# A change to a kernel

A Trainium2 kernel in raw Bass. Each change is traced through the code before it is run; then its result is given, and at the end why.

## The inputs

From the reference program:

~~~python
kernel_name = 'mk_perceiver_d2_seqx_r8_4fb63a'
~~~

The reference program's inputs, by name, type and shape:

~~~text
x: float32 [4, 128, 128]
ctx_1024: float32 [4, 2048, 128]
mask_BxS2_bk1: bool [4, 2048]
L0_xattn_Wq: float32 [128, 128]
L0_xattn_bq: float32 [128]
L0_xattn_Wk: float32 [128, 128]
L0_xattn_bk: float32 [128]
L0_xattn_Wv: float32 [128, 128]
L0_xattn_bv: float32 [128]
L0_xattn_Wo: float32 [128, 128]
L0_xattn_bo: float32 [128]
L0_attn_ln_w: float32 [128]
L0_attn_ln_b: float32 [128]
L0_attn_qkv_w: float32 [384, 128]
L0_attn_qkv_b: float32 [384]
L0_attn_out_w: float32 [128, 128]
L0_attn_out_b: float32 [128]
L0_ffn_wqkv: float32 [2, 128, 1536]
L0_ffn_q_scale: float32 [2, 64]
L0_ffn_k_scale: float32 [2, 64]
L0_ffn_wo: float32 [2, 512, 128]
L0_ffn_ln_g: float32 [2, 128]
L0_ffn_ln_b: float32 [2, 128]
L0_ffn_w1: float32 [2, 128, 682]
L0_ffn_b1: float32 [2, 682]
L0_ffn_w2: float32 [2, 341, 128]
L0_ffn_b2: float32 [2, 128]
L1_xattn_Wq: float32 [128, 128]
L1_xattn_bq: float32 [128]
L1_xattn_Wk: float32 [128, 128]
L1_xattn_bk: float32 [128]
L1_xattn_Wv: float32 [128, 128]
L1_xattn_bv: float32 [128]
L1_xattn_Wo: float32 [128, 128]
L1_xattn_bo: float32 [128]
L1_attn_W_spin: float32 [128, 128]
L1_attn_b_spin: float32 [128]
L1_attn_W_global: float32 [128, 128]
L1_attn_W_J: float32 [128, 128]
L1_attn_beta: float32 [1]
L1_ffn_gate_w: float32 [128, 8]
L1_ffn_sh_gate: float32 [128, 256]
L1_ffn_sh_up: float32 [128, 256]
L1_ffn_sh_down: float32 [256, 128]
L1_ffn_rt_gate: float32 [8, 128, 256]
L1_ffn_rt_up: float32 [8, 128, 256]
L1_ffn_rt_down: float32 [8, 256, 128]
~~~

## The kernel

This version passes the check below. Parts that the changes do not touch are left out, as marked.

~~~python
import concourse.bass as bass
from concourse import mybir
from contextlib import ExitStack
F32 = mybir.dt.float32
BF16 = mybir.dt.bfloat16
U8 = mybir.dt.uint8
ALU = mybir.AluOpType
ACT = mybir.ActivationFunctionType
AX = mybir.AxisListType
P = 128
B = 4
D = 128
H = 16
HD = D // H
CTX = 2048
TILES = CTX // P
PAIRS = H // 2
QUADS = H // 4
BANK = 512
CHUNKS = CTX // BANK
VW = HD + 1
STACK = 6 * HD
PART_K = (0, 0, 0, 1, 1, 2)
PART_Q = (0, 1, 2, 0, 1, 0)
MASK_ROW = 2 * STACK
KROWS_MAX = MASK_ROW + 1
KROWS_EXP = MASK_ROW + 4
MASKED = -1.0e25
SLOTS = QUADS * TILES
AHEAD = 24
MAX_PLAN = [0, 0, 0] + [2 if t in (4, 8, 12) else 1 for t in range(3, SLOTS)]
KEYS_MID_AT = (2, 4, 5, 7)
MAX_ROWS_AT = 12
FH = 8
FD = 64
INNER = FH * FD
HID = 341
HT = (128, 128, 85)
E = 8
EI = 256
def spread(ap, axis, n):
    shape = list(ap.shape)
    assert shape[axis] == 1
    shape[axis] = n
    return ap.broadcast_to(shape)
def perceiver(nc, a, out):
    ctx = ExitStack()
    with ctx:
        def sb(name, shape, dt=F32):
            return ctx.enter_context(nc.sbuf_tensor(name, shape, dt))
        sems, loads = {}, {}
        def sem(name):
            if name not in sems:
                sems[name] = ctx.enter_context(nc.semaphore(name))
            return sems[name]
        NORMS = ("xattn0", "a0", "a1", "f0", "g0", "g1", "xattn1", "s1", "m1")
        APART = {"norm_ready": ("f0",), "normT_psum": ("a0", "f0"), "normT_ready": ("a0", "f0")}
        def nth(signal, tag):
            return [t for t in NORMS if t not in APART.get(signal, ())].index(tag) + 1
# ... lines 60 to 64 left out
        k_part = [sb(f"k_part{i}", [P, CTX], BF16) for i in range(3)]
# ... lines 66 to 112 left out
        mask_bias = sb("mask_bias", [P, B * CTX // P], BF16)
# ... lines 114 to 127 left out
        HALF = PAIRS * CTX // 2
# ... lines 129 to 140 left out
        ps = ctx.enter_context(nc.psum_tensor("ps", [P, 8, BANK], F32))
        E0, OB, XB = 4, 6, 7
        k_dram = nc.dram_tensor("k_dram", (3, P, CTX), BF16, kind="Internal").ap()
        m_dram = nc.dram_tensor("m_dram", (B, CTX), BF16, kind="Internal").ap()
        q_dram = nc.dram_tensor("q_dram", (3, P, B * P), BF16, kind="Internal").ap()
        block = ctx.enter_context(nc.Block())
        def flat(ap):
            return ap.rearrange("p b q -> p (b q)")
# ... lines 149 to 211 left out
        MU = 2 * E + 2
# ... lines 213 to 243 left out
            def weigh(u):
                b, half = u // 2, u % 2
                pe.wait_ge(sem("a_exp_ready"), u + 1)
                if half == 0:
                    pe.wait_ge(sem("a_v_ready"), b + 2)
                    if b:
                        pe.wait_ge(sem("a_sums_ready"), b)
                for i in range(8):
                    h = 8 * half + i
                    last = pe.matmul(ps[32 * (h % 4):32 * (h % 4) + VW, OB, h // 4 * P:(h // 4 + 1) * P],
                                     a_v[:, b, h, :], a_probs[u % 2][:, i, :], start=True, stop=True)
                last.then_inc(sem("a_probs_used"), 1)
# ... lines 256 to 311 left out
            def weigh(b):
                pe.wait_ge(sem("f_probsTa_ready"), n + b + 1)
                pe.wait_ge(sem("f_probsTb_ready"), n + b + 1)
                if b:
                    pe.wait_ge(sem("f_oT_ready"), n + b)
                for h in range(FH):
                    last = pe.matmul(ps[FD * (h % 2):FD * (h % 2) + FD, OB, h // 2 * P:(h // 2 + 1) * P],
                                     f_v[b][:, h * FD:(h + 1) * FD], f_probsT[:, h, :], start=True, stop=True)
                last.then_inc(sem("f_o_psum"), 1)
# ... lines 321 to 432 left out
            def rows_from(bank):
                return ps[:, bank, :].rearrange("p (b q) -> p b q", b=B)
# ... lines 435 to 510 left out
            def rows_from(bank):
                return ps[:, bank, :].rearrange("p (b q) -> p b q", b=B)
# ... lines 513 to 539 left out
        def wide(v, n):
            return spread(v.rearrange("p (a b) -> p a b", b=1), 2, n)
# ... lines 542 to 753 left out
        def pool_middle1(pool, rstd_of):
            rstd_of("s1")
            rstd_of("m1")
        FREED_BY = {"T": "ctxT_ready", "K": "k_rest_ready", "V": "v_ready", "M": "max_taken"}
        @block.sync
        def _(sp):
            def load(dst, src, name):
                sp.dma_start(dst, src).then_inc(sem(name), 16)
                loads[name] = loads.get(name, 0) + 16
            def col(ap):
                return ap.rearrange("(p a) -> p a", a=1)
            def rows(ap):
                return spread(ap.rearrange("(a n) -> a n", a=1), 0, P)
            def load_context(b):
                src = a["ctx"][bass.ds(b, 1), :, :].rearrange("o (t p) d -> p (o t) d", p=P)
                for half in (slice(0, P // 2), slice(P // 2, P)):
                    sp.dma_start(ctx_in[half, :, :], src[half]).then_inc(sem("ctx_in_ready"), 16)
            def store_queries(l):
                if l:
                    sp.wait_ge(sem("qstack_ready"), 192)
                for i in range(3):
                    sp.wait_ge(sem(f"q_part{i}_ready"), l + 1)
                    sp.dma_start(q_dram[i], q_part[i][:, :]).then_inc(sem("q_stored"), 16)
            def stack_queries(l, par):
                if par == 0:
                    sp.wait_ge(sem("q_stored"), 48 * (l + 1))
                    sp.wait_ge(sem("qstack_cleared"), 2)
                for r in range(6):
                    lo = (2 * r + par) * HD
                    src = q_dram[PART_Q[r]].rearrange("(j e d) n -> e d j n", e=2, d=HD)[par]
                    sp.dma_start(qstack[lo:lo + HD, :, par, :, :].rearrange("d j b q -> d j (b q)"), src)\
                      .then_inc(sem("qstack_ready"), 16)
            def stack_rows(i, parity, lo, hi):
                for r in range(6):
                    if PART_K[r] == i:
                        dst = kstack[2 * HD * r:2 * HD * (r + 1), bass.ds(parity, 1), lo:hi, :]
                        src = k_dram[i][lo * 2 * HD:hi * 2 * HD].rearrange("(j p) n -> p j n", p=2 * HD)
                        sp.dma_start(dst.rearrange("p o j n -> p (o j) n"), src)\
                          .then_inc(sem("first_k_stacked" if hi == 2 else "kstack_ready"), 16)
            def stack_keys(n, parity):
                sp.wait_ge(sem("kstack_ready"), n * 96)
                for i in range(3):
                    per = (2, 4, 1)[i]
                    sp.wait_ge(sem(f"k_part{i}_ready"), n * per + per)
                    sp.dma_start(k_dram[i], k_part[i][:, :]).then_inc(sem("k_stored"), 16)
                    sp.wait_ge(sem("k_stored"), n * 48 + 16 * (i + 1))
                    stack_rows(i, parity, 0, PAIRS)
            def store_first_keys(i, group):
                sp.wait_ge(sem(f"k_part{i}_ready"), (2, 4, 1)[i])
                rows = (slice(0, 4 * HD), slice(4 * HD, P))[group]
                sp.dma_start(k_dram[i][rows], k_part[i][rows, :]).then_inc(sem(("first_k_stored", "k_stored")[group]), 16)
            def stack_first_keys(group):
                sp.wait_ge(sem(("first_k_stored", "k_stored")[group]), 48)
                for i in range(3):
                    stack_rows(i, 0, *((0, 2), (2, PAIRS))[group])
            def stack_mask(b, parity):
                src = spread(m_dram[bass.ds(b, 1), :].rearrange("o (a n) -> o a n", a=1), 1, PAIRS)
                dst = kstack[MASK_ROW:MASK_ROW + 1, bass.ds(parity, 1), :, :].rearrange("d o j n -> d (o j) n")
                sp.dma_start(dst, src).then_inc(sem("mask_stacked"), 16)
            def rows_under(parities):
                times = len(parities) * PAIRS * CTX // BANK
                src = spread(row_init[MASK_ROW:KROWS_EXP, :].rearrange("d (a n) -> d a n", a=1), 1, times)
                dst = kstack[MASK_ROW:KROWS_EXP, parities[0]:, :, :].rearrange("d o j (c n) -> d (o j c) n", n=BANK)
                sp.dma_start(dst, src).then_inc(sem("rows_stacked"), 16)
            def cross_weights(l):
                for n in ("k", "q", "v", "o"):
                    src = a[f"L{l}_xattn_b{n}"]
                    load(wx[l][n][:, :], a[f"L{l}_xattn_W{n}"], f"w_{n}{l}")
                    load(bx[l][n][:, :], col(src) if n in "qk" else rows(src), f"w_{n}{l}")
            def weights_after():
                cross_weights(1)
                load(wqkv0[:, :], a["L0_attn_qkv_wT"], "w_a0")
                load(bqkv0[:, :], rows(a["L0_attn_qkv_b"]), "w_a0")
                load(wout0[:, :], a["L0_attn_out_wT"], "w_a0")
                load(bout0[:, :], rows(a["L0_attn_out_b"]), "w_a0")
                load(lnw0[:, :], col(a["L0_attn_ln_w"]), "w_a0")
                load(lnb0[:, :], col(a["L0_attn_ln_b"]), "w_a0")
                load(headmask[:, :], a["c_headmask"], "w_a0")
                load(rot[:, :, :], a["c_rot"], "w_rot")
                for l in range(2):
                    for i, n in enumerate(("q", "k")):
                        s = a[f"L0_ffn_{n}_scale"][l]
                        load(rot_scale[:, l, 2 * i, :], rows(s), "w_rot")
                        load(rot_scale[:, l, 2 * i + 1, 0:32], rows(s[32:64]), "w_rot")
                        load(rot_scale[:, l, 2 * i + 1, 32:64], rows(s[0:32]), "w_rot")
                load(band[:, :], a["c_band"], "w_rot")
                load(shift[:, :], a["c_shift"], "w_f0")
                for l in range(2):
                    load(wqkvf[:, l, :], a["L0_ffn_wqkv"][l], "w_f0")
                    load(wof[:, l, :, :], a["L0_ffn_wo"][l].rearrange("(t p) n -> p t n", p=P), "w_f0")
                    load(w1f[:, l, :], a["L0_ffn_w1"][l], "w_f0")
                    load(w2f[:, l, 0:2, :], a["L0_ffn_w2"][l, 0:2 * P, :].rearrange("(t p) n -> p t n", p=P), "w_f0")
                    load(w2f[0:HT[2], l, 2, :], a["L0_ffn_w2"][l, 2 * P:HID, :], "w_f0")
                    load(lgf[:, l:l + 1], col(a["L0_ffn_ln_g"][l]), "w_f0")
                    load(lbf[:, l:l + 1], col(a["L0_ffn_ln_b"][l]), "w_f0")
                    load(b2f[:, l, :], rows(a["L0_ffn_b2"][l]), "w_f0")
                    for ag in range(2):
                        for m in range(3):
                            lo = ag * HID + m * P
                            load(b1f[0:HT[m], l, ag, m:m + 1], col(a["L0_ffn_b1"][l, lo:lo + HT[m]]), "w_f0")
                load(wspin[:, :], a["L1_attn_W_spinT"], "w_a1")
                load(bspin_col[:, :], col(a["L1_attn_b_spin"]), "w_a1")
                load(bspin_row[:, :], rows(a["L1_attn_b_spin"]), "w_a1")
                load(wglob[:, :], a["L1_attn_W_globalT"], "w_a1")
                load(wj[:, :], a["L1_attn_W_JT"], "w_a1")
                load(beta[:, :], rows(a["L1_attn_beta"]), "w_a1")
                load(wgate[:, :], a["L1_ffn_gate_w"], "w_m1")
                load(erank[:, :, :], spread(a["c_erank"].rearrange("(a b) e -> a b e", a=1), 0, P), "w_m1")
# ... lines 862 to 865 left out
            load(mask_u8[:, :], a["mask"].rearrange("(p f) -> p f", p=P), "mask_loaded")
            sp.wait_ge(sem("row_init_ready"), 2)
            rows_under((0, 1))
            for l in range(2):
                n0 = B * l
                if l:
                    sp.wait_ge(sem("q_part2_ready"), 2)
                    rows_under((1,))
                store_queries(l)
                if l == 0:
                    store_first_keys(0, 0)
                stack_queries(l, 0)
                if l == 0:
                    store_first_keys(1, 0)
                    store_first_keys(2, 0)
                stack_queries(l, 1)
                if l:
                    sp.wait_ge(sem("rows_stacked"), 32)
                if l == 0:
                    stack_first_keys(0)
                    for i in range(3):
                        store_first_keys(i, 1)
                    stack_first_keys(1)
                with sp.Fori(0, B - 1) as b:
                    sp.wait_ge(sem("ctxT_psum"), b * 2 + (2 * n0 + 2))
                    load_context(b + 1)
                    nxt_parity = sp.snap((b + 1) % 2)
                    if l:
                        sp.wait_ge(sem("k_part0_ready"), b * 2 + (2 * n0 + 4))
                        stack_mask(b + 1, nxt_parity)
                    stack_keys(b + (n0 + 1), nxt_parity)
                if l == 0:
                    sp.wait_ge(sem("ctxT_psum"), 2 * B)
                    load_context(0)
                    sp.wait_ge(sem("mask_bias_ready"), 1)
                    sp.dma_start(m_dram.rearrange("b (p f) -> (b p) f", p=P // B), mask_bias[:, :])\
                      .then_inc(sem("mask_stored"), 16)
                    weights_after()
                    sp.wait_ge(sem("k_part0_ready"), 2 * B + 2)
                    sp.wait_ge(sem("mask_stored"), 16)
                    stack_mask(0, 0)
                    stack_keys(B, 0)
            sp.wait_ge(sem("v_psum"), 4 * B)
            load(gate_up[:, 0, :, :], a["L1_ffn_rt_gate"].rearrange("e k n -> k e n"), "w_e")
            load(gate_up[:, 1, :, :], a["L1_ffn_rt_up"].rearrange("e k n -> k e n"), "w_e")
# ... lines 911 to 918 left out
        def _(pe):
            def transposes(src, bank, ready, count, name):
                pe.wait_ge(sem(ready), count)
                for b in range(B):
                    last = pe.transpose(ps[:, bank, b * P:(b + 1) * P], src[:, b, :], ident[:, :])
                last.then_inc(sem(name), 1)
# ... lines 925 to 928 left out
            def transpose_context(n, prev):
                for u in range(2):
                    bank = free_pair(prev)
                    if u == 0:
                        pe.wait_ge(sem("ctx_in_ready"), n * 32 + 32)
                    for t in range(8):
                        last = pe.transpose(ps[:, bank + t // 4, (t % 4) * P:(t % 4 + 1) * P],
                                            ctx_in[:, 8 * u + t, :], ident[:, :])
                    last.then_inc(sem("ctxT_psum"), 1)
                    prev.append([("T", n * 2 + (u + 1))])
            def project_keys(l, n, prev):
                for u in range(2):
                    bank = free_pair(prev)
                    pe.wait_ge(sem("ctxT_ready"), n * 2 + (u + 1))
                    for c in range(2):
                        lo = (2 * u + c) * BANK
                        last = pe.matmul(ps[:, bank + c, :], wx[l]["k"][:, :], ctxT[:, lo:lo + BANK],
                                         start=True, stop=True)
                    last.then_inc(sem("k_psum"), 1)
                    prev.append([("K", n * 2 + (u + 1))])
            def project_values(l, n, prev, halves=(0, 1)):
                for u in halves:
                    bank = free_pair(prev)
                    for t in range(8):
                        tile = 8 * u + t
                        last = pe.matmul(ps[:, bank + t // 4, (t % 4) * P:(t % 4 + 1) * P],
                                         ctxT[:, tile * P:(tile + 1) * P], wx[l]["v"][:, :], start=True, stop=True)
                    last.then_inc(sem("v_psum"), 1)
                    prev.append([("V", n * 2 + (u + 1))])
            def max_chunk(n, b, parity, j, c, prev, first=False):
                i, k = c // 4, c % 4
                if c % 2 == 0:
                    free_pair(prev)
                bank = 2 * (len(prev) % 2) + c % 2
                if j == 0 and c == 0 and not first:
                    pe.wait_ge(sem("kstack_ready"), n * 96 + 96)
                pair, half = 2 * j + i // 2, i % 2
                last = pe.matmul(ps[:, bank, :], qstack[0:KROWS_MAX, pair, half, b, :],
                                 kstack[0:KROWS_MAX, parity, pair, k * BANK:(k + 1) * BANK], start=True, stop=True)
                if c % 2:
                    last.then_inc(sem("max_psum"), 1)
                    prev.append([("M", n * 32 + (8 * j + c // 2 + 1))])
            def max_rows(n, j, first=False):
                pe.wait_ge(sem("neg_split_ready"), n * 4 + (j + 1))
                if first:
                    pe.wait_ge(sem("consts_ready"), 1)
                for i in range(4):
                    last = pe.matmul(ps[MASK_ROW:KROWS_EXP, XB, i * P:(i + 1) * P], neg_split[:, i, :], ident_bf[:, :],
                                     start=True, stop=True)
                last.then_inc(sem("max_rows_psum"), 1)
            def weigh(n, s):
                j, t = s // TILES, s % TILES
                pe.wait_ge(sem("exp_ready"), n * 64 + (s + 1))
                if t == 0 and j >= 1:
                    pe.wait_ge(sem("sums_ready"), n * 4 + j)
                for i in range(4):
                    last = pe.matmul(ps[32 * i:32 * i + VW, OB, 0:P], vones[:, t, 4 * j + i, :],
                                     probs[:, s % 4, i, :], start=(t == 0), stop=(t == TILES - 1))
                last.then_inc(sem("probs_used"), 1)
            def transpose_sums(n, j):
                pe.wait_ge(sem("sums_ready"), n * 4 + (j + 1))
                pe.transpose(ps[:, XB, 0:P], sums[:, :], ident[:, :]).then_inc(sem("sumsT_psum"), 1)
            def second_pass(l, n, b, parity, nxt, prev):
                g = AHEAD
                for s in range(SLOTS):
                    j, t = s // TILES, s % TILES
                    if t == 0:
                        pe.wait_ge(sem("max_rows_ready"), n * 4 + (j + 1))
                    if s >= 2:
                        pe.wait_ge(sem("exp_ready"), n * 64 + (s - 1))
                    for p in range(2):
                        pair = 2 * j + p
                        last = pe.matmul(ps[:, E0 + s % 2, p * 2 * P:(p + 1) * 2 * P],
                                         kstack[0:KROWS_EXP, parity, pair, t * P:(t + 1) * P],
                                         qstack[0:KROWS_EXP, pair, :, b, :], start=True, stop=True)
                    last.then_inc(sem("scores_psum"), 1)
                    for _ in range(MAX_PLAN[s]):
                        if g < SLOTS:
                            max_chunk(n, b, parity, g // 16, g % 16, prev)
                        elif nxt is not None and g < SLOTS + AHEAD:
                            if l and g == SLOTS:
                                pe.wait_ge(sem("mask_stacked"), b * 16 + 32)
                            max_chunk(*nxt, g // 16 - QUADS, g % 16, prev)
                        g += 1
                    if s == 1:
                        pe.wait_ge(sem("v_ready"), n * 2 + 2)
                    if s >= 1:
                        weigh(n, s - 1)
                    if t == 3 and j >= 1:
                        transpose_sums(n, j - 1)
                    if t == MAX_ROWS_AT:
                        if j < QUADS - 1:
                            max_rows(n, j + 1)
                        elif nxt is not None:
                            max_rows(nxt[0], 0)
            def end_pass(l, n, nxt, prev):
                if nxt is not None:
                    project_values(l, nxt[0], prev, (0,))
                weigh(n, SLOTS - 1)
                if nxt is not None:
                    project_values(l, nxt[0], prev, (1,))
                else:
                    pe.wait_ge(sem("attended"), n * 4 + (QUADS - 1))
                transpose_sums(n, QUADS - 1)
            def project_out(l):
                transposes(attn_tok, XB, "attended", 16 * (l + 1), "attnT_psum")
                pe.wait_ge(sem(f"w_o{l}"), loads[f"w_o{l}"])
                pe.wait_ge(sem("attnT_ready"), l + 1)
                for b in range(B):
                    last = pe.matmul(ps[:, OB, b * P:(b + 1) * P], xnT[:, b, :], wx[l]["o"][:, :], start=True, stop=True)
                last.then_inc(sem("xo_psum"), 1)
            def cross_attention(l):
                n0 = B * l
                prev = [[], []]
                if l == 0:
                    transpose_context(n0, prev)
                if l:
                    pe.wait_ge(sem("w_v1"), loads["w_v1"])
                    project_values(l, n0, prev)
                transposes(xn, XB, "norm_ready", nth("norm_ready", f"xattn{l}"), "normT_psum")
                pe.wait_ge(sem("normT_ready"), nth("normT_ready", f"xattn{l}"))
                pe.wait_ge(sem(f"w_q{l}"), loads[f"w_q{l}"])
                pe.matmul(ps[:, OB, :], wx[l]["q"][:, :], xnT[:, :, :].rearrange("p b q -> p (b q)"),
                          start=True, stop=True).then_inc(sem("q_psum"), 1)
                if l == 0:
                    pe.wait_ge(sem("w_k0"), loads["w_k0"])
                    project_keys(l, n0, prev)
                    pe.wait_ge(sem("w_v0"), loads["w_v0"])
                    project_values(l, n0, prev)
                    pe.wait_ge(sem("first_k_stacked"), 96)
                    pe.wait_ge(sem("qstack_cleared"), 2)
                pe.wait_ge(sem("qstack_ready"), 192 * (l + 1))
                pe.wait_ge(sem("rows_stacked"), 16 * (l + 1))
                if l:
                    pe.wait_ge(sem("mask_stacked"), 16)
                for g in range(AHEAD):
                    if l == 0 and g == 16:
                        pe.wait_ge(sem("kstack_ready"), 96)
                    max_chunk(n0, 0, 0, g // 16, g % 16, prev, first=(l == 0))
                    if g == 19:
                        max_rows(n0, 0, first=(l == 0))
                def before(n):
                    return [[("V", n * 2 + 1), ("M", n * 32 + (AHEAD // 2 - 1))],
                            [("V", n * 2 + 2), ("M", n * 32 + AHEAD // 2)]]
                with pe.Fori(0, B - 1) as b:
                    n = b + n0
                    parity, nxt_parity, nb = pe.snap(b % 2), pe.snap((b + 1) % 2), pe.snap(b + 1)
                    prev = before(n)
                    transpose_context(n + 1, prev)
                    project_keys(l, n + 1, prev)
                    nxt = (n + 1, nb, nxt_parity)
                    second_pass(l, n, b, parity, nxt, prev)
                    end_pass(l, n, nxt, prev)
                    assert len(prev) % 2 == 0
                n, b, parity = n0 + B - 1, B - 1, (B - 1) % 2
                prev = before(n)
                if l == 0:
                    pe.wait_ge(sem("w_k1"), loads["w_k1"])
                    transpose_context(n + 1, prev)
                    project_keys(1, n + 1, prev)
                second_pass(l, n, b, parity, None, prev)
                end_pass(l, n, None, prev)
                project_out(l)
            pe.wait_ge(sem("w_base"), loads["w_base"])
            cross_attention(0)
# ... lines 1094 to 1097 left out
        def _(act):
            def copy(dst, src):
                return act.activation(dst, src, ACT.Copy)
            def context_rows(n, first=False):
                for u in range(2):
                    act.wait_ge(sem("ctxT_psum"), n * 2 + (u + 1))
                    if u == 0 and not first:
                        act.wait_ge(sem("v_psum"), n * 2)
                    copy(ctxT[:, u * 2 * BANK:(u + 1) * 2 * BANK],
                         ps[:, 2 * u:2 * u + 2, :].rearrange("p a c -> p (a c)")).then_inc(sem("ctxT_ready"), 1)
            def keys_high(l, n, first=False):
                for u in range(2):
                    act.wait_ge(sem("k_psum"), n * 2 + (u + 1))
                    if u == 0 and not first:
                        act.wait_ge(sem("k_stored"), n * 48)
                    act.activation(k_part[0][:, u * 2 * BANK:(u + 1) * 2 * BANK],
                                   ps[:, 2 * u:2 * u + 2, :].rearrange("p a c -> p (a c)"),
                                   ACT.Identity, bias=bx[l]["k"][:, :]).then_inc(sem("k_part0_ready"), 1)
            def keys_mid(n, c):
                act.wait_ge(sem("k_rest_ready"), n * 2 + (c // 2 + 1))
                cols = slice(c * BANK, (c + 1) * BANK)
                copy(k_part[1][:, cols], k_rest[:, cols]).then_inc(sem("k_part1_ready"), 1)
            def take_max_rows(n, b, j):
                act.wait_ge(sem("max_rows_psum"), n * 4 + (j + 1))
                for p in range(2):
                    last = copy(qstack[MASK_ROW:KROWS_EXP, 2 * j + p, :, b, :],
                                ps[MASK_ROW:KROWS_EXP, XB, p * 2 * P:(p + 1) * 2 * P]
                                .rearrange("r (h q) -> r h q", h=2))
                last.then_inc(sem("max_rows_ready"), 1)
            def take_sums(n, j):
                act.wait_ge(sem("probs_used"), n * 64 + 16 * (j + 1))
                copy(sums[:, :], ps[:, OB, 0:P]).then_inc(sem("sums_ready"), 1)
            def second_pass(n, b, nxt, nxt_keys):
                for s in range(SLOTS):
                    j, t = s // TILES, s % TILES
                    act.wait_ge(sem("scores_psum"), n * 64 + (s + 1))
                    if s >= 4:
                        act.wait_ge(sem("probs_used"), n * 64 + (s - 3))
                    act.activation(probs[:, s % 4, :, :], ps[:, E0 + s % 2, :]
                                   .rearrange("p (i q) -> p i q", i=4), ACT.Exp, scale=HD ** -0.5)\
                       .then_inc(sem("exp_ready"), 1)
                    if t == 0 and j >= 1:
                        take_sums(n, j - 1)
                    if t == MAX_ROWS_AT:
                        if j < QUADS - 1:
                            take_max_rows(n, b, j + 1)
                        elif nxt is not None:
                            take_max_rows(*nxt, 0)
                    if nxt_keys is not None and s in KEYS_MID_AT:
                        keys_mid(nxt_keys, KEYS_MID_AT.index(s))
                take_sums(n, QUADS - 1)
            def norm_rows(tag):
                act.wait_ge(sem("normT_psum"), nth("normT_psum", tag))
                copy(xnT[:, :, :], ps[:, XB, :].rearrange("p (b q) -> p b q", b=B)).then_inc(sem("normT_ready"), 1)
            def cross_attention(l):
                n0 = B * l
                if l == 0:
                    context_rows(n0, first=True)
                norm_rows(f"xattn{l}")
                if l == 0:
                    act.wait_ge(sem("w_k0"), loads["w_k0"])
                    keys_high(l, n0, first=True)
                    for c in range(CHUNKS):
                        keys_mid(n0, c)
                take_max_rows(n0, 0, 0)
                with act.Fori(0, B - 1) as b:
                    n, nb = b + n0, act.snap(b + 1)
                    context_rows(n + 1)
                    keys_high(l, n + 1)
                    second_pass(n, b, (n + 1, nb), n + 1)
                n, b = n0 + B - 1, B - 1
                if l == 0:
                    context_rows(n + 1)
                    act.wait_ge(sem("w_k1"), loads["w_k1"])
                    keys_high(1, n + 1)
                second_pass(n, b, None, n + 1 if l == 0 else None)
                act.wait_ge(sem("attnT_psum"), l + 1)
                copy(xnT[:, :, :], ps[:, XB, :].rearrange("p (b q) -> p b q", b=B)).then_inc(sem("attnT_ready"), 1)
            act.wait_ge(sem("psum_cleared"), 1)
# ... lines 1177 to 1181 left out
        def _(dve):
            chain = [0]
            def link(ins):
                chain[0] += 1
                ins.then_inc(sem("dve_chain"), 1)
                dve.wait_ge(sem("dve_chain"), chain[0])
            def norm(src, dst, tag, link=link):
                for b in range(B):
# ... lines 1190 to 1200 left out
                return last
            def values(l, n):
                for u in range(2):
                    dve.wait_ge(sem("v_psum"), n * 2 + (u + 1))
                    for c in range(2):
                        bias = spread(bx[l]["v"][:, :].rearrange("p (a n) -> p a n", a=1), 1, 4)
                        last = dve.tensor_tensor(
                            vones[:, 8 * u + 4 * c:8 * u + 4 * c + 4, :, 0:HD],
                            ps[:, 2 * u + c, :].rearrange("p (t h d) -> p t h d", t=4, h=H),
                            bias.rearrange("p t (h d) -> p t h d", h=H), ALU.add)
                    last.then_inc(sem("v_ready"), 1)
            def keys_rest(l, n, first=False):
                for u in range(2):
                    dve.wait_ge(sem("k_part0_ready"), n * 2 + (u + 1))
                    if u == 0 and not first:
                        dve.wait_ge(sem("k_part2_ready"), n)
                    cols = slice(u * 2 * BANK, (u + 1) * 2 * BANK)
                    dve.scalar_tensor_tensor(k_rest[:, cols], ps[:, 2 * u:2 * u + 2, :].rearrange("p a c -> p (a c)"),
                                             bx[l]["k"][:, :], k_part[0][:, cols], ALU.add, ALU.subtract)\
                       .then_inc(sem("k_rest_ready"), 1)
            def take_max(n, j, m):
                dve.wait_ge(sem("max_psum"), n * 32 + (8 * j + m + 1))
                bank = 2 * (m % 2)
                dve.reduce_max(max_part[:, m // 2, m % 2:m % 2 + 1],
                               ps[:, bank:bank + 2, :].rearrange("p a c -> p (a c)"), axis=AX.X)\
                   .then_inc(sem("max_taken"), 1)
# ... lines 1227 to 1236 left out
            def attend(n, b, j, link):
                dve.wait_ge(sem("sumsT_psum"), n * 4 + (j + 1))
                sumsT = ps[:, XB, 0:P].rearrange("p (i w) -> p i w", i=4)
                link(dve.reciprocal(rden[:, :], sumsT[:, :, HD]))
                dst = attn_tok[:, b, 4 * HD * j:4 * HD * (j + 1)].rearrange("p (i d) -> p i d", i=4)
                weight = spread(rden[:, :].rearrange("p (i a) -> p i a", a=1), 2, HD)
                dve.tensor_tensor(dst, sumsT[:, :, 0:HD], weight, ALU.mult).then_inc(sem("attended"), 1)
            LINKS = 4 * QUADS + QUADS
            def second_pass(n, b, n_next, link):
                for m in range(AHEAD // 2, (AHEAD + SLOTS) // 2):
                    j = m // 8
                    if m >= AHEAD // 2 + 8 and m % 8 == 6:
                        attend(n, b, j - 2, link)
                    at = (n, j) if j < QUADS else (n_next, j - QUADS) if n_next is not None else None
                    if at is not None:
                        take_max(*at, m % 8)
                        if m % 8 == 7:
                            split_max(*at, link)
            def cross_attention(l):
# ... lines 1256 to 1267 left out
                dve.tensor_tensor(q_part[2][:, :], q_rest[1], q_part[1][:, :], ALU.subtract)\
                   .then_inc(sem("q_part2_ready"), 1)
                if l == 0:
                    dve.wait_ge(sem("w_k0"), loads["w_k0"])
# ... lines 1272 to 1275 left out
                        dve.wait_ge(sem("k_part1_ready"), 2 * u + 2)
                        last = dve.tensor_tensor(k_part[2][:, cols], k_rest[:, cols], k_part[1][:, cols], ALU.subtract)
                    last.then_inc(sem("k_part2_ready"), 1)
                dve.wait_ge(sem(f"w_v{l}"), loads[f"w_v{l}"])
                values(l, n0)
                for m in range(AHEAD // 2):
                    take_max(n0, m // 8, m % 8)
                    if m == 7:
                        split_max(n0, 0, link, first=(l == 0))
                start = chain[0]
                if l == 0:
                    dve.wait_ge(sem("mask_loaded"), loads["mask_loaded"])
                    dve.tensor_scalar(mask_bias[:, :], mask_u8[:, :], 1.0, -MASKED, ALU.subtract, ALU.mult)\
                       .then_inc(sem("mask_bias_ready"), 1)
                with dve.Fori(0, B - 1) as b:
                    within = [0]
                    def link_b(ins):
                        within[0] += 1
                        ins.then_inc(sem("dve_chain"), 1)
                        dve.wait_ge(sem("dve_chain"), b * LINKS + (start + within[0]))
                    keys_rest(l, b + (n0 + 1))
                    second_pass(b + n0, b, b + (n0 + 1), link_b)
                    values(l, b + (n0 + 1))
                    attend(b + n0, b, QUADS - 1, link_b)
                    assert within[0] == LINKS, within
                chain[0] += (B - 1) * LINKS
                if l == 0:
                    dve.wait_ge(sem("w_k1"), loads["w_k1"])
                    keys_rest(1, n0 + B)
                second_pass(n0 + B - 1, B - 1, None, link)
                attend(n0 + B - 1, B - 1, QUADS - 1, link)
                dve.wait_ge(sem(f"w_o{l}"), loads[f"w_o{l}"])
                dve.wait_ge(sem("xo_psum"), l + 1)
                bias = spread(bx[l]["o"][:, :].rearrange("p (a n) -> p a n", a=1), 1, B)
# ... lines 1310 to 1324 left out
        def _(pool):
            def alone(ins, name, count):
                ins.then_inc(sem(name), 1)
                pool.wait_ge(sem(name), count)
            def rstd_of(tag):
                pool.wait_ge(sem("norm_var"), nth("norm_var", tag))
                alone(pool.tensor_tensor(rstd[:, :], veps[:, :], half_neg[:, :], ALU.pow),
                      "norm_rstd", nth("norm_rstd", tag))
            def split_keys(n):
                pool.wait_ge(sem("k_stored"), n * 48)
                pool.wait_ge(sem("k_part1_ready"), n * 4 + 4)
                alone(pool.tensor_tensor(k_part[2][:, :], k_rest[:, :], k_part[1][:, :], ALU.subtract),
                      "k_part2_ready", n + 1)
            def cross_attention(l):
                if l:
                    rstd_of("xattn1")
                with pool.Fori(0, B - 1) as b:
                    split_keys(b + (B * l + 1))
                if l == 0:
                    split_keys(B)
# ... lines 1345 to 1357 left out
_TRANSPOSED = ("L0_attn_qkv_w", "L0_attn_out_w", "L1_attn_W_spin", "L1_attn_W_global", "L1_attn_W_J")
def _constants(np):
# ... lines 1360 to 1371 left out
    return {
# ... lines 1373 to 1377 left out
        "c_erank": np.tile(np.arange(E, 0, -1, dtype=np.float32), (B, 1)),
    }
def kernel(**inputs):
# ... lines 1381 to 1396 left out
    for name, v in host.items():
        arrays[f"in_{name}"] = v
        aps[name] = nc.dram_tensor(f"in_{name}", v.shape, mybir.dt.from_np(v.dtype), kind="ExternalInput").ap()
    out = nc.dram_tensor("out_0", (B, P, D), F32, kind="ExternalOutput").ap()
# ... lines 1401 to 1404 left out
~~~

## The check

Each version is built for the chip and then run in the instruction-level simulator with its race detector on. The run must end, and the outputs must be finite and agree with the reference within bounds. A version can fail by a data race, a semaphore race, a deadlock, NaN or inf, wrong values, a read of memory that it has not written, or a refusal by the build. The simulator fills memory that was never written with NaN and refuses most reads of bytes that still belong to an earlier tile.

## Change 1, to the kernel above

~~~diff
--- before.py
+++ after.py
@@ -755,6 +755,8 @@
             rstd_of("s1")
             rstd_of("m1")
         FREED_BY = {"T": "ctxT_ready", "K": "k_rest_ready", "V": "v_ready", "M": "max_taken"}
+        def stored(n):
+            return n * 48 + 32
         @block.sync
         def _(sp):
             def load(dst, src, name):
@@ -796,16 +798,11 @@
                     per = (2, 4, 1)[i]
                     sp.wait_ge(sem(f"k_part{i}_ready"), n * per + per)
                     sp.dma_start(k_dram[i], k_part[i][:, :]).then_inc(sem("k_stored"), 16)
-                    sp.wait_ge(sem("k_stored"), n * 48 + 16 * (i + 1))
+                    sp.wait_ge(sem("k_stored"), stored(n - 1) + 16 * (i + 1))
                     stack_rows(i, parity, 0, PAIRS)
-            def store_first_keys(i, group):
+            def store_first_keys(i, rows, name):
                 sp.wait_ge(sem(f"k_part{i}_ready"), (2, 4, 1)[i])
-                rows = (slice(0, 4 * HD), slice(4 * HD, P))[group]
-                sp.dma_start(k_dram[i][rows], k_part[i][rows, :]).then_inc(sem(("first_k_stored", "k_stored")[group]), 16)
-            def stack_first_keys(group):
-                sp.wait_ge(sem(("first_k_stored", "k_stored")[group]), 48)
-                for i in range(3):
-                    stack_rows(i, 0, *((0, 2), (2, PAIRS))[group])
+                sp.dma_start(k_dram[i][rows], k_part[i][rows, :]).then_inc(sem(name), 16)
             def stack_mask(b, parity):
                 src = spread(m_dram[bass.ds(b, 1), :].rearrange("o (a n) -> o a n", a=1), 1, PAIRS)
                 dst = kstack[MASK_ROW:MASK_ROW + 1, bass.ds(parity, 1), :, :].rearrange("d o j n -> d (o j) n")
@@ -821,7 +818,6 @@
                     load(wx[l][n][:, :], a[f"L{l}_xattn_W{n}"], f"w_{n}{l}")
                     load(bx[l][n][:, :], col(src) if n in "qk" else rows(src), f"w_{n}{l}")
             def weights_after():
-                cross_weights(1)
                 load(wqkv0[:, :], a["L0_attn_qkv_wT"], "w_a0")
                 load(bqkv0[:, :], rows(a["L0_attn_qkv_b"]), "w_a0")
                 load(wout0[:, :], a["L0_attn_out_wT"], "w_a0")
@@ -866,45 +862,55 @@
             load(mask_u8[:, :], a["mask"].rearrange("(p f) -> p f", p=P), "mask_loaded")
             sp.wait_ge(sem("row_init_ready"), 2)
             rows_under((0, 1))
-            for l in range(2):
-                n0 = B * l
-                if l:
-                    sp.wait_ge(sem("q_part2_ready"), 2)
-                    rows_under((1,))
-                store_queries(l)
-                if l == 0:
-                    store_first_keys(0, 0)
-                stack_queries(l, 0)
-                if l == 0:
-                    store_first_keys(1, 0)
-                    store_first_keys(2, 0)
-                stack_queries(l, 1)
-                if l:
-                    sp.wait_ge(sem("rows_stacked"), 32)
-                if l == 0:
-                    stack_first_keys(0)
-                    for i in range(3):
-                        store_first_keys(i, 1)
-                    stack_first_keys(1)
-                with sp.Fori(0, B - 1) as b:
-                    sp.wait_ge(sem("ctxT_psum"), b * 2 + (2 * n0 + 2))
-                    load_context(b + 1)
-                    nxt_parity = sp.snap((b + 1) % 2)
-                    if l:
-                        sp.wait_ge(sem("k_part0_ready"), b * 2 + (2 * n0 + 4))
-                        stack_mask(b + 1, nxt_parity)
-                    stack_keys(b + (n0 + 1), nxt_parity)
-                if l == 0:
-                    sp.wait_ge(sem("ctxT_psum"), 2 * B)
-                    load_context(0)
-                    sp.wait_ge(sem("mask_bias_ready"), 1)
-                    sp.dma_start(m_dram.rearrange("b (p f) -> (b p) f", p=P // B), mask_bias[:, :])\
-                      .then_inc(sem("mask_stored"), 16)
-                    weights_after()
-                    sp.wait_ge(sem("k_part0_ready"), 2 * B + 2)
-                    sp.wait_ge(sem("mask_stored"), 16)
-                    stack_mask(0, 0)
-                    stack_keys(B, 0)
+            first, others = slice(0, 4 * HD), slice(4 * HD, P)
+            sp.wait_ge(sem("ctxT_psum"), 2)
+            load_context(1)
+            store_queries(0)
+            store_first_keys(0, slice(0, P), "part0_stored")
+            stack_queries(0, 0)
+            for i in (1, 2):
+                store_first_keys(i, first, "first_k_stored")
+            stack_queries(0, 1)
+            sp.wait_ge(sem("part0_stored"), 16)
+            sp.wait_ge(sem("first_k_stored"), 32)
+            for i in range(3):
+                stack_rows(i, 0, 0, 2)
+            for i in (1, 2):
+                store_first_keys(i, others, "k_stored")
+            sp.wait_ge(sem("k_stored"), stored(0))
+            for i in range(3):
+                stack_rows(i, 0, 2, PAIRS)
+            sp.wait_ge(sem("ctxT_psum"), 4)
+            load_context(2)
+            cross_weights(1)
+            with sp.Fori(0, B - 1) as b:
+                stack_keys(b + 1, sp.snap((b + 1) % 2))
+                sp.wait_ge(sem("ctxT_psum"), b * 2 + 6)
+                load_context(sp.snap((b + 3) % 4))
+            sp.wait_ge(sem("mask_bias_ready"), 1)
+            sp.dma_start(m_dram.rearrange("b (p f) -> (b p) f", p=P // B), mask_bias[:, :])\
+              .then_inc(sem("mask_stored"), 16)
+            weights_after()
+            sp.wait_ge(sem("k_part0_ready"), 2 * B + 2)
+            sp.wait_ge(sem("mask_stored"), 16)
+            stack_mask(0, 0)
+            stack_keys(B, 0)
+            store_queries(1)
+            rows_under((1,))
+            stack_queries(1, 0)
+            stack_queries(1, 1)
+            load_context(2)
+            sp.wait_ge(sem("rows_stacked"), 32)
+            def stack_next(b):
+                parity = (b + 1) % 2 if isinstance(b, int) else sp.snap((b + 1) % 2)
+                sp.wait_ge(sem("k_part0_ready"), b * 2 + (2 * B + 4))
+                stack_mask(b + 1, parity)
+                stack_keys(b + (B + 1), parity)
+            stack_next(0)
+            sp.wait_ge(sem("ctxT_psum"), 2 * (B + 3))
+            load_context(3)
+            with sp.Fori(1, B - 1) as b:
+                stack_next(b)
             sp.wait_ge(sem("v_psum"), 4 * B)
             load(gate_up[:, 0, :, :], a["L1_ffn_rt_gate"].rearrange("e k n -> k e n"), "w_e")
             load(gate_up[:, 1, :, :], a["L1_ffn_rt_up"].rearrange("e k n -> k e n"), "w_e")
@@ -1021,15 +1027,19 @@
                             max_rows(n, j + 1)
                         elif nxt is not None:
                             max_rows(nxt[0], 0)
-            def end_pass(l, n, nxt, prev):
-                if nxt is not None:
-                    project_values(l, nxt[0], prev, (0,))
+            def end_pass(n, prev, l_values=None, l_context=None, l_keys=None):
+                if l_values is not None:
+                    project_values(l_values, n + 1, prev, (0,))
                 weigh(n, SLOTS - 1)
-                if nxt is not None:
-                    project_values(l, nxt[0], prev, (1,))
+                if l_values is not None:
+                    project_values(l_values, n + 1, prev, (1,))
                 else:
                     pe.wait_ge(sem("attended"), n * 4 + (QUADS - 1))
                 transpose_sums(n, QUADS - 1)
+                if l_context is not None:
+                    transpose_context(n + 2, prev)
+                if l_keys is not None:
+                    project_keys(l_keys, n + 2, prev)
             def project_out(l):
                 transposes(attn_tok, XB, "attended", 16 * (l + 1), "attnT_psum")
                 pe.wait_ge(sem(f"w_o{l}"), loads[f"w_o{l}"])
@@ -1043,8 +1053,7 @@
                 if l == 0:
                     transpose_context(n0, prev)
                 if l:
-                    pe.wait_ge(sem("w_v1"), loads["w_v1"])
-                    project_values(l, n0, prev)
+                    project_keys(1, n0 + 1, prev)
                 transposes(xn, XB, "norm_ready", nth("norm_ready", f"xattn{l}"), "normT_psum")
                 pe.wait_ge(sem("normT_ready"), nth("normT_ready", f"xattn{l}"))
                 pe.wait_ge(sem(f"w_q{l}"), loads[f"w_q{l}"])
@@ -1055,6 +1064,8 @@
                     project_keys(l, n0, prev)
                     pe.wait_ge(sem("w_v0"), loads["w_v0"])
                     project_values(l, n0, prev)
+                    transpose_context(1, prev)
+                    project_keys(l, 1, prev)
                     pe.wait_ge(sem("first_k_stacked"), 96)
                     pe.wait_ge(sem("qstack_cleared"), 2)
                 pe.wait_ge(sem("qstack_ready"), 192 * (l + 1))
@@ -1067,27 +1078,31 @@
                     max_chunk(n0, 0, 0, g // 16, g % 16, prev, first=(l == 0))
                     if g == 19:
                         max_rows(n0, 0, first=(l == 0))
-                def before(n):
-                    return [[("V", n * 2 + 1), ("M", n * 32 + (AHEAD // 2 - 1))],
-                            [("V", n * 2 + 2), ("M", n * 32 + AHEAD // 2)]]
-                with pe.Fori(0, B - 1) as b:
+                with pe.Fori(0, B - 2) as b:
                     n = b + n0
                     parity, nxt_parity, nb = pe.snap(b % 2), pe.snap((b + 1) % 2), pe.snap(b + 1)
-                    prev = before(n)
-                    transpose_context(n + 1, prev)
-                    project_keys(l, n + 1, prev)
+                    prev = [[("K", n * 2 + 3), ("M", n * 32 + (AHEAD // 2 - 1))],
+                            [("K", n * 2 + 4), ("M", n * 32 + AHEAD // 2)]]
                     nxt = (n + 1, nb, nxt_parity)
                     second_pass(l, n, b, parity, nxt, prev)
-                    end_pass(l, n, nxt, prev)
+                    end_pass(n, prev, l, l, l)
                     assert len(prev) % 2 == 0
-                n, b, parity = n0 + B - 1, B - 1, (B - 1) % 2
-                prev = before(n)
+                n = n0 + B - 2
+                prev = [[("K", n * 2 + 3)], [("K", n * 2 + 4)]]
+                second_pass(l, n, B - 2, 0, (n + 1, B - 1, 1), prev)
                 if l == 0:
                     pe.wait_ge(sem("w_k1"), loads["w_k1"])
-                    transpose_context(n + 1, prev)
-                    project_keys(1, n + 1, prev)
-                second_pass(l, n, b, parity, None, prev)
-                end_pass(l, n, None, prev)
+                    end_pass(n, prev, 0, 1, 1)
+                else:
+                    end_pass(n, prev, 1)
+                n = n0 + B - 1
+                second_pass(l, n, B - 1, 1, None, prev)
+                if l == 0:
+                    pe.wait_ge(sem("w_v1"), loads["w_v1"])
+                    pe.wait_ge(sem("attended"), n * 4 + (QUADS - 1))
+                    end_pass(n, prev, 1, 1)
+                else:
+                    end_pass(n, prev)
                 project_out(l)
             pe.wait_ge(sem("w_base"), loads["w_base"])
             cross_attention(0)
@@ -1109,12 +1124,17 @@
                 for u in range(2):
                     act.wait_ge(sem("k_psum"), n * 2 + (u + 1))
                     if u == 0 and not first:
-                        act.wait_ge(sem("k_stored"), n * 48)
+                        if first is None:
+                            act.wait_ge(sem("part0_stored"), 16)
+                        else:
+                            act.wait_ge(sem("k_stored"), stored(n - 1))
                     act.activation(k_part[0][:, u * 2 * BANK:(u + 1) * 2 * BANK],
                                    ps[:, 2 * u:2 * u + 2, :].rearrange("p a c -> p (a c)"),
                                    ACT.Identity, bias=bx[l]["k"][:, :]).then_inc(sem("k_part0_ready"), 1)
-            def keys_mid(n, c):
+            def keys_mid(n, c, first=False):
                 act.wait_ge(sem("k_rest_ready"), n * 2 + (c // 2 + 1))
+                if c == 0 and not first:
+                    act.wait_ge(sem("k_stored"), stored(n - 1))
                 cols = slice(c * BANK, (c + 1) * BANK)
                 copy(k_part[1][:, cols], k_rest[:, cols]).then_inc(sem("k_part1_ready"), 1)
             def take_max_rows(n, b, j):
@@ -1153,24 +1173,32 @@
                 n0 = B * l
                 if l == 0:
                     context_rows(n0, first=True)
+                else:
+                    keys_high(1, n0 + 1)
                 norm_rows(f"xattn{l}")
                 if l == 0:
                     act.wait_ge(sem("w_k0"), loads["w_k0"])
                     keys_high(l, n0, first=True)
                     for c in range(CHUNKS):
-                        keys_mid(n0, c)
+                        keys_mid(n0, c, first=True)
+                    context_rows(1)
+                    keys_high(l, 1, first=None)
                 take_max_rows(n0, 0, 0)
-                with act.Fori(0, B - 1) as b:
+                with act.Fori(0, B - 2) as b:
                     n, nb = b + n0, act.snap(b + 1)
-                    context_rows(n + 1)
-                    keys_high(l, n + 1)
                     second_pass(n, b, (n + 1, nb), n + 1)
-                n, b = n0 + B - 1, B - 1
+                    context_rows(n + 2)
+                    keys_high(l, n + 2)
+                n = n0 + B - 2
+                second_pass(n, B - 2, (n + 1, B - 1), n + 1)
                 if l == 0:
-                    context_rows(n + 1)
                     act.wait_ge(sem("w_k1"), loads["w_k1"])
-                    keys_high(1, n + 1)
-                second_pass(n, b, None, n + 1 if l == 0 else None)
+                    context_rows(n + 2)
+                    keys_high(1, n + 2)
+                n = n0 + B - 1
+                second_pass(n, B - 1, None, n + 1 if l == 0 else None)
+                if l == 0:
+                    context_rows(n + 2)
                 act.wait_ge(sem("attnT_psum"), l + 1)
                 copy(xnT[:, :, :], ps[:, XB, :].rearrange("p (b q) -> p b q", b=B)).then_inc(sem("attnT_ready"), 1)
             act.wait_ge(sem("psum_cleared"), 1)
@@ -1276,8 +1304,10 @@
                         dve.wait_ge(sem("k_part1_ready"), 2 * u + 2)
                         last = dve.tensor_tensor(k_part[2][:, cols], k_rest[:, cols], k_part[1][:, cols], ALU.subtract)
                     last.then_inc(sem("k_part2_ready"), 1)
-                dve.wait_ge(sem(f"w_v{l}"), loads[f"w_v{l}"])
-                values(l, n0)
+                if l == 0:
+                    dve.wait_ge(sem("w_v0"), loads["w_v0"])
+                    values(l, n0)
+                keys_rest(l, n0 + 1)
                 for m in range(AHEAD // 2):
                     take_max(n0, m // 8, m % 8)
                     if m == 7:
@@ -1287,23 +1317,31 @@
                     dve.wait_ge(sem("mask_loaded"), loads["mask_loaded"])
                     dve.tensor_scalar(mask_bias[:, :], mask_u8[:, :], 1.0, -MASKED, ALU.subtract, ALU.mult)\
                        .then_inc(sem("mask_bias_ready"), 1)
-                with dve.Fori(0, B - 1) as b:
+                with dve.Fori(0, B - 2) as b:
                     within = [0]
                     def link_b(ins):
                         within[0] += 1
                         ins.then_inc(sem("dve_chain"), 1)
                         dve.wait_ge(sem("dve_chain"), b * LINKS + (start + within[0]))
-                    keys_rest(l, b + (n0 + 1))
                     second_pass(b + n0, b, b + (n0 + 1), link_b)
                     values(l, b + (n0 + 1))
                     attend(b + n0, b, QUADS - 1, link_b)
+                    keys_rest(l, b + (n0 + 2))
                     assert within[0] == LINKS, within
-                chain[0] += (B - 1) * LINKS
+                chain[0] += (B - 2) * LINKS
+                n = n0 + B - 2
+                second_pass(n, B - 2, n + 1, link)
+                values(l, n + 1)
+                attend(n, B - 2, QUADS - 1, link)
                 if l == 0:
                     dve.wait_ge(sem("w_k1"), loads["w_k1"])
-                    keys_rest(1, n0 + B)
-                second_pass(n0 + B - 1, B - 1, None, link)
-                attend(n0 + B - 1, B - 1, QUADS - 1, link)
+                    keys_rest(1, n + 2)
+                n = n0 + B - 1
+                second_pass(n, B - 1, None, link)
+                if l == 0:
+                    dve.wait_ge(sem("w_v1"), loads["w_v1"])
+                    values(1, n + 1)
+                attend(n, B - 1, QUADS - 1, link)
                 dve.wait_ge(sem(f"w_o{l}"), loads[f"w_o{l}"])
                 dve.wait_ge(sem("xo_psum"), l + 1)
                 bias = spread(bx[l]["o"][:, :].rearrange("p (a n) -> p a n", a=1), 1, B)
@@ -1331,7 +1369,7 @@
                 alone(pool.tensor_tensor(rstd[:, :], veps[:, :], half_neg[:, :], ALU.pow),
                       "norm_rstd", nth("norm_rstd", tag))
             def split_keys(n):
-                pool.wait_ge(sem("k_stored"), n * 48)
+                pool.wait_ge(sem("k_stored"), stored(n - 1))
                 pool.wait_ge(sem("k_part1_ready"), n * 4 + 4)
                 alone(pool.tensor_tensor(k_part[2][:, :], k_rest[:, :], k_part[1][:, :], ALU.subtract),
                       "k_part2_ready", n + 1)
~~~

### Trace

1. Hunks in order.
- `stored(n)` is new, `n * 48 + 32`. `stack_keys` waits on it for `k_stored`.
- `store_first_keys` takes rows and a semaphore. `part0_stored` is new and `stack_first_keys` is gone. Touches `k_dram`, `kstack`.
- SP body: context loads move earlier, `cross_weights(1)` moves before the loop, layer 1 is unrolled with `stack_next`. Touches `ctx_in`, `mask_stacked`, `rows_stacked`, `q_dram`.
- PE: `end_pass` also transposes context n+2 and projects its keys; keys 1 and 5 are projected before the first `max_chunk` of their layers. Touches PSUM banks 0-3.
- ACT: `keys_high`, `context_rows` move with them; `keys_mid` gains a `k_stored` wait.
- DVE: `keys_rest` and `values` move. Pool: `split_keys` waits on `stored(n - 1)`.

2. Do the `k_stored` counts fit? Set 0 puts part 0 on `part0_stored` (16), rows 0:32 of parts 1 and 2 on `first_k_stored` (32), and their other rows on `k_stored` (32 = `stored(0)`). `stack_keys(1)` then waits 48, 64, 80, and 80 is `stored(1)`. For n=4 the last wait is 176+48=224=`stored(4)`; `keys_high(1, 5)` waits 224. For n=7 it ends at 368. The arithmetic agrees.

3. May `keys_mid(1)` overwrite `k_part[1]` while rows 0:32 are still being stored? It waits `k_stored` 32, and SP issues those stores only after `sp.wait_ge(sem("first_k_stored"), 32)`. Closed by that line. `k_part[0]` is guarded by `part0_stored` 16 for n=1.

4. Context loads. The sequence is 0, 1, 2, then loop b=0,1,2 gives (b+3)%4 = 3, 0, 1, then 2, 3: contexts for n=0..7. Loop waits are 6, 8, 10, so ctx 1 (n=5) overwrites n=4's data after its transposes. `load_context(2)` for n=6 has no own wait, but `store_queries(1)` needs layer 1's q, and PE transposes n=5 in `end_pass(n, prev, 1, 1)` before `project_out(0)`. Load 3 waits 14, that is n=6. All ordered.

5. Banks and `ctxT`. In the PE loop the `prev` lists cover K of n+1 and the last M pairs; on n=2 and n=3 `prev` continues unrolled. `free_pair` is left out, so its waiting is only inferred from `FREED_BY`. In layer 1 `project_keys(1, 5)` starts with empty `prev`, but waits `ctxT_ready` 11 and 12, which are ACT's reads of the same bank pairs. What the middle stages leave in banks 0-3 is not printed. ACT overwrites `ctxT` for n=5 after `v_psum` 10, values of n=4. DVE and ACT trace PE's order on n=0, n=2 and n=3, with `LINKS` still 20 per pass and `(B - 2) * LINKS` in the chain. No cycle appears.

6. kstack parity. `stack_keys(2)` rewrites parity 0 after `k_part0_ready` 6, whose keys PE projects after all matmuls of pass 0. The Trainium skill's tensor engine page says matmuls complete in program order, so pass 0's reads are finished. n=4 and n=6 follow the same way.

7. Does anything order `stack_keys(1)` writing `k_dram[0]` after the first stacking reads? The readers are `stack_rows(i, 0, 0, 2)`, reading `k_dram[0][0:32]` and incrementing `first_k_stacked`. The writer is `sp.dma_start(k_dram[i], k_part[i][:, :])` with i=0. Its waits are `kstack_ready` 96, met by the `(2, PAIRS)` stackings only, and `k_part0_ready` 4.

8. Formerly `k_part0_ready` 4 came after PE's `pe.wait_ge(sem("first_k_stacked"), 96)`, since keys 1 were projected inside the PE loop. Now `transpose_context(1, prev)` and `project_keys(l, 1, prev)` stand before that wait. ACT's `keys_high(l, 1, first=None)` waits only `k_psum` and `part0_stored`. SP also waits `ctxT_psum` 4, likewise before PE's wait. So no semaphore path leads from `first_k_stacked` to the write of `k_dram[0]`.

9. Does the shared SP queue close it? The DMA page of the Trainium skill says completion is not FIFO per issuing engine, and nothing orders DMAs across the 16 engines. It also says that when a later descriptor on one queue of an engine completes, an earlier one has finished reading. With `kstack_ready` 96 reached by later DMAs of like 16-partition shape, the reads are probably over on the chip. That is a timing property of rings rather than a semaphore edge, and a detector that orders by semaphores sees an unordered read and write. Parts 1 and 2 are safe: their new values need `keys_mid(1)` in ACT's second pass, behind `scores_psum`, behind PE's wait.

10. `mask_stacked` in layer 1. `stack_mask(0, 0)` adds 16 and `stack_next(0)` issues `stack_mask(1, 1)`, adding 16 more. PE's first wait is `pe.wait_ge(sem("mask_stacked"), 16)`. Does the second increment come after that wait? It waits `k_part0_ready` 12, keys n=5, which PE now projects at the start of `cross_attention(1)`, ahead of the mask wait; formerly they were projected after it. SP's other waits (among them `k_stored`, `qstack_ready`, `rows_stacked`, `q_part2_ready`) do not include `mask_stacked`. So both DMAs' increments can count towards 16. The skill's DMA page warns of exactly this for two DMAs in flight on one semaphore.

11. Remaining: `rows_stacked` 32 is waited by SP before `stack_mask(1, 1)` and by PE before chunks. `store_queries(1)` keeps its `qstack_ready` 192 guard. `w_k1` and `w_v1` are issued before the loop and waited before use. These close.

12. Ranking. Step 8 is met first, in layer 0, on `k_dram[0]`; step 10 comes later, as a semaphore race in layer 1. Both lose an order that a PE wait supplied. The doubt is whether the detector credits in-order reads or increments on a single DMA queue; if so, the version could pass. The forecast is a data race on DRAM.

Verdict before the run: it fails with a data race (chance of passing: 33 in 100).

### Result

The version failed with a semaphore race.

~~~text
SemaphoreRace: PE (I-4560) waits for semaphore $136 mask_stacked >= 16, which can be met by SP (I-290) (incremented it to 16) and also by SP (I-333) (incremented it to 32): on hardware the wait may pass after either.
~~~

## Trying a fix

Step 10 found it: I-290 is `stack_mask(0, 0)`, reaching 16, and I-333 the mask in `stack_next(0)`, reaching 32, around PE's wait I-4560. SP must see 16 before that second mask. Step 8's `first_k_stacked` is the same lost order, so SP waits there too.

~~~diff
--- before.py
+++ after.py
@@ -884,4 +884,5 @@
             load_context(2)
             cross_weights(1)
+            sp.wait_ge(sem("first_k_stacked"), 96)
             with sp.Fori(0, B - 1) as b:
                 stack_keys(b + 1, sp.snap((b + 1) % 2))
@@ -902,4 +903,5 @@
             load_context(2)
             sp.wait_ge(sem("rows_stacked"), 32)
+            sp.wait_ge(sem("mask_stacked"), 16)
             def stack_next(b):
                 parity = (b + 1) % 2 if isinstance(b, int) else sp.snap((b + 1) % 2)
~~~

The second mask is now issued after the 16 that PE counts, and later masks follow `k_part0_ready` 14 and 16, behind PE's waits for 32 and 48. Part 0 of `k_dram` is rewritten only after its six first stackings. Both new waits count DMAs already issued, so neither should deadlock. The main risk is a bank or semaphore race in left-out lines that this message hid. Chance of passing: 82 in 100.

The patched version passed the check.

The run confirms that the two waits together pass; neither was tested alone, and no chip ran the version. The `mask_stacked` wait cures the reported fault; the other is more order than needed. "SP must see 16" is too strong: ordering after PE's wait also serves. "The same lost order" does not hold: `kstack_ready` 96 already orders `k_dram[0]`. Of "its six first stackings", three read part 0.

## Why change 1 failed

PE's layer-1 `pe.wait_ge(sem("mask_stacked"), 16)` decides the case. An increment that it does not count is safe when ordered after the wait, or after the increments that the wait counts. `stack_next(0)` had neither. Before change 1, keys 5 were projected in PE's loop, after the mask wait, and so `k_part0_ready` 12 put the second increment after it. The repair supplies the other order: SP sees 16 before it issues the second mask.

A chip would probably be unharmed by the failing version. Before the second mask DMA, `stack_keys(B, 0)` makes SP wait for later `k_dram` stores, 128 rows each and so likely on all 16 engines. The Trainium skill's DMA page says a semaphore increment lands only after every earlier write of its engine, so mask 0 has landed by then. This was not run on a chip.

The trace in hindsight. Step 10 found the reported fault, with the right 12 and the right moved projection, but step 12 ranked it below step 8. Step 9 went wrong. It quoted that a completed later descriptor means an earlier one on the same queue of an engine has finished reading, then called this "a timing property of rings rather than a semaphore edge". The page states it as a guarantee. SP waits `kstack_ready` 96, all six later `(2, PAIRS)` stackings; like the `(0, 2)` ones they move 16 partitions and should use the same 16 engines. The reads of `k_dram[0]` are then over before it is rewritten.

The patched version adds a wait there, so its pass does not test this point; the failing run reported no race on `k_dram`.

Step 10 also applied the in-flight warning without checking that both mask DMAs could be in flight. The `k_stored` waits in `stack_keys(B, 0)` stand between them.

To carry over. When work is moved ahead of a counted wait, follow its signals to see whether they now release the next increment of that same semaphore before the wait, and whether anything else orders that increment after the wait or after the increments that it counts. Before calling a DRAM reuse a race, check whether a later completion on the same engines and queue already proves the earlier reads finished.
